# Expert slots of both MoE layers reduced from two 128-row tiles to one, with buffers, PSUM banks and semaphore counts restated through a tile-count constant

A Trainium2 kernel in raw Bass, reviewed for correctness before it was run.

## The reference

~~~python
import numpy as np
import jax
import jax.numpy as jnp
def _softmax(x, axis=-1):
    return jax.nn.softmax(x, axis=axis)
def _gelu(x):
    return jax.nn.gelu(x, approximate=True)
def _silu(x):
    return jax.nn.silu(x)
def _sigmoid(x):
    return jax.nn.sigmoid(x)
def _layernorm(x, axis=-1, eps=1e-05):
    m = jnp.mean(x, axis=axis, keepdims=True)
    v = jnp.var(x, axis=axis, keepdims=True)
    return (x - m) / jnp.sqrt(v + eps)
def _scatter_add(tgt, idx, src, axis=0):
    return tgt.at[idx].add(src)
def _segment_sum(src, seg, n):
    return jax.ops.segment_sum(src, seg, n)
kernel_name = 'mk_xattn_ffn_d2_seqx_r4_0787e5'
def setup_inputs(seed: int=0):
    np.random.seed(seed)
    _w = jnp.asarray
    def _rec_inputs():
        import jax
        import jax.numpy as jnp
        _rk = jax.random.key(seed)
        x = -0.0002928 + 1 * jax.random.normal(jax.random.fold_in(_rk, 1), (2, 1024, 256), jnp.float32)
        _lenS = 1024 - jax.random.randint(jax.random.fold_in(_rk, 7), (2,), 0, max(1, 1024 // 4) + 1, jnp.int32)
        _lenS2 = 77 - jax.random.randint(jax.random.fold_in(_rk, 8), (2,), 0, max(1, 77 // 4) + 1, jnp.int32)
        _ctx_1024P = jax.random.normal(jax.random.fold_in(_rk, 11), (2, 16, 256), jnp.float32)
        _ctx_1024c = jax.random.dirichlet(jax.random.fold_in(_rk, 511), 0.3 * jnp.ones((16,), jnp.float32), (2, 77))
        _ctx_1024t = jnp.einsum('bsk,bkd->bsd', _ctx_1024c, _ctx_1024P)
        _ctx_1024t = _ctx_1024t * jax.lax.rsqrt(jnp.mean(jnp.square(_ctx_1024t)) + 1e-12) * 0.953939
        ctx_1024 = -1.39393e-06 + 0.999914 * (_ctx_1024t + 0.3 * jax.random.normal(jax.random.fold_in(_rk, 611), (2, 77, 256), jnp.float32))
        return (x, ctx_1024)
    x, ctx_1024 = _rec_inputs()
    def _L0_xattn_setup():
        import jax, jax.numpy as jnp
        import numpy as np
        EPS = 1e-06
        def rmsnorm(x, scale):
            ms = jnp.mean(jnp.square(x), axis=-1, keepdims=True)
            return x * jax.lax.rsqrt(ms + EPS) * scale
        key = jax.random.key(seed)
        ks = jax.random.split(key, 8)
        B, Q, K, D, H, DH = (2, 512, 512, 256, 16, 64)
        s = 1.0 / np.sqrt(D)
        return {'inputs_q': jax.random.normal(ks[0], (B, Q, D), jnp.float32), 'inputs_kv': jax.random.normal(ks[1], (B, K, D), jnp.float32), 'Wq': jax.random.normal(ks[2], (D, H, DH), jnp.float32) * s, 'Wk': jax.random.normal(ks[3], (D, H, DH), jnp.float32) * s, 'Wv': jax.random.normal(ks[4], (D, H, DH), jnp.float32) * s, 'scale_q': jnp.ones((DH,), jnp.float32), 'scale_k': jnp.ones((DH,), jnp.float32), 'Wo': jax.random.normal(ks[5], (H, DH, D), jnp.float32) * (1.0 / np.sqrt(H * DH)), 'bo': jnp.zeros((D,), jnp.float32)}
    _L0_xattn_all = _L0_xattn_setup()
    _L0_xattn_in = {k: v for k, v in _L0_xattn_all.items() if k in ('Wq', 'Wk', 'Wv', 'scale_q', 'scale_k', 'Wo', 'bo')}
    del _L0_xattn_all
    def _L0_ffn_setup():
        import jax, jax.numpy as jnp
        import numpy as np
        D, H, E, K = (256, 256, 8, 2)
        def _moe(x, router_w, w_in, b_in, w_out, b_out):
            B, S, Dm = x.shape
            T = B * S
            x2 = x.reshape(T, Dm)
            logits = x2 @ router_w
            probs = jax.nn.softmax(logits, axis=-1)
            top_p, top_e = jax.lax.top_k(probs, K)
            flat_e = top_e.reshape(-1)
            flat_p = top_p.reshape(-1)
            tok = jnp.repeat(jnp.arange(T), K)
            order = jnp.argsort(flat_e)
            se, sp, st = (flat_e[order], flat_p[order], tok[order])
            xd = x2[st]
            N = xd.shape[0]
            h = jnp.zeros((N, H), x.dtype)
            for e in range(E):
                m = (se == e)[:, None]
                h = h + jnp.where(m, jax.nn.gelu(xd @ w_in[e] + b_in[e]), 0.0)
            y = jnp.zeros((N, Dm), x.dtype)
            for e in range(E):
                m = (se == e)[:, None]
                y = y + jnp.where(m, h @ w_out[e] + b_out[e], 0.0)
            y = y * sp[:, None]
            out = jnp.zeros((T, Dm), x.dtype).at[st].add(y)
            return out.reshape(B, S, Dm)
        key = jax.random.key(seed)
        ks = jax.random.split(key, 5)
        s = lambda k, shape, scale: jax.random.normal(k, shape, dtype=jnp.float32) * scale
        return {'input_batch': s(ks[0], (2, 128, D), 1.0), 'router_w': s(ks[1], (D, E), D ** (-0.5)), 'w_in': s(ks[2], (E, D, H), D ** (-0.5)), 'b_in': jnp.zeros((E, H), jnp.float32), 'w_out': s(ks[3], (E, H, D), H ** (-0.5)), 'b_out': jnp.zeros((E, D), jnp.float32)}
    _L0_ffn_all = _L0_ffn_setup()
    _L0_ffn_in = {k: v for k, v in _L0_ffn_all.items() if k in ('router_w', 'w_in', 'b_in', 'w_out', 'b_out')}
    del _L0_ffn_all
    def _L1_xattn_setup():
        import jax, jax.numpy as jnp
        import numpy as np
        D1, D2, D3 = (256, 256, 256)
        key = jax.random.key(seed)
        k1, k2, kw, kb = jax.random.split(key, 4)
        x1 = jax.random.normal(k1, (8, 512, D1), dtype=jnp.float32)
        x2 = jax.random.normal(k2, (8, 512, D2), dtype=jnp.float32)
        bound = 1.0 / np.sqrt(D1 + D2)
        W = jax.random.uniform(kw, (D3, D1 + D2), minval=-bound, maxval=bound, dtype=jnp.float32)
        b = jax.random.uniform(kb, (D3,), minval=-bound, maxval=bound, dtype=jnp.float32)
        return {'x1': x1, 'x2': x2, 'W': W, 'b': b}
    _L1_xattn_all = _L1_xattn_setup()
    _L1_xattn_in = {k: v for k, v in _L1_xattn_all.items() if k in ('W', 'b')}
    del _L1_xattn_all
    def _L1_ffn_setup():
        import jax, jax.numpy as jnp
        import numpy as np
        B, S, D, H, E, K = (4, 512, 256, 1024, 8, 2)
        key = jax.random.key(seed)
        ks = jax.random.split(key, 7)
        s_d = 1.0 / np.sqrt(D)
        s_h = 1.0 / np.sqrt(H)
        return {'x': jax.random.normal(ks[0], (B, S, D), dtype=jnp.float32), 'router_w': jax.random.uniform(ks[1], (E, D), jnp.float32, -s_d, s_d), 'router_b': jax.random.uniform(ks[2], (E,), jnp.float32, -s_d, s_d), 'w1': jax.random.uniform(ks[3], (E, H, D), jnp.float32, -s_d, s_d), 'b1': jax.random.uniform(ks[4], (E, H), jnp.float32, -s_d, s_d), 'w2': jax.random.uniform(ks[5], (E, D, H), jnp.float32, -s_h, s_h), 'b2': jax.random.uniform(ks[6], (E, D), jnp.float32, -s_h, s_h)}
    _L1_ffn_all = _L1_ffn_setup()
    _L1_ffn_in = {k: v for k, v in _L1_ffn_all.items() if k in ('router_w', 'router_b', 'w1', 'b1', 'w2', 'b2')}
    del _L1_ffn_all
    return {'x': x, 'ctx_1024': ctx_1024, 'L0_xattn_Wq': _L0_xattn_in['Wq'], 'L0_xattn_Wk': _L0_xattn_in['Wk'], 'L0_xattn_Wv': _L0_xattn_in['Wv'], 'L0_xattn_scale_q': _L0_xattn_in['scale_q'], 'L0_xattn_scale_k': _L0_xattn_in['scale_k'], 'L0_xattn_Wo': _L0_xattn_in['Wo'], 'L0_xattn_bo': _L0_xattn_in['bo'], 'L0_ffn_router_w': _L0_ffn_in['router_w'], 'L0_ffn_w_in': _L0_ffn_in['w_in'], 'L0_ffn_b_in': _L0_ffn_in['b_in'], 'L0_ffn_w_out': _L0_ffn_in['w_out'], 'L0_ffn_b_out': _L0_ffn_in['b_out'], 'L1_xattn_W': _L1_xattn_in['W'], 'L1_xattn_b': _L1_xattn_in['b'], 'L1_ffn_router_w': _L1_ffn_in['router_w'], 'L1_ffn_router_b': _L1_ffn_in['router_b'], 'L1_ffn_w1': _L1_ffn_in['w1'], 'L1_ffn_b1': _L1_ffn_in['b1'], 'L1_ffn_w2': _L1_ffn_in['w2'], 'L1_ffn_b2': _L1_ffn_in['b2']}
def reference(x, ctx_1024, L0_xattn_Wq, L0_xattn_Wk, L0_xattn_Wv, L0_xattn_scale_q, L0_xattn_scale_k, L0_xattn_Wo, L0_xattn_bo, L0_ffn_router_w, L0_ffn_w_in, L0_ffn_b_in, L0_ffn_w_out, L0_ffn_b_out, L1_xattn_W, L1_xattn_b, L1_ffn_router_w, L1_ffn_router_b, L1_ffn_w1, L1_ffn_b1, L1_ffn_w2, L1_ffn_b2):
    import jax
    import jax.numpy as jnp
    def _L0_xattn_ref(inputs_q, inputs_kv, Wq, Wk, Wv, scale_q, scale_k, Wo, bo):
        import jax, jax.numpy as jnp
        import numpy as np
        EPS = 1e-06
        def rmsnorm(x, scale):
            ms = jnp.mean(jnp.square(x), axis=-1, keepdims=True)
            return x * jax.lax.rsqrt(ms + EPS) * scale
        softmax_axis = -1
        q = jnp.einsum('bqd,dhe->bqhe', inputs_q, Wq)
        k = jnp.einsum('bkd,dhe->bkhe', inputs_kv, Wk)
        v = jnp.einsum('bkd,dhe->bkhe', inputs_kv, Wv)
        q = rmsnorm(q, scale_q)
        k = rmsnorm(k, scale_k)
        q = q / jnp.sqrt(jnp.asarray(q.shape[-1], q.dtype))
        attn = jnp.einsum('bqhe,bkhe->bhqk', q, k)
        attn = jax.nn.softmax(attn, axis=softmax_axis)
        x = jnp.einsum('bhqk,bkhe->bqhe', attn, v)
        out = jnp.einsum('bqhe,hed->bqd', x, Wo) + bo
        return out
    def _L0_ffn_ref(input_batch, router_w, w_in, b_in, w_out, b_out):
        import jax, jax.numpy as jnp
        import numpy as np
        D, H, E, K = (256, 256, 8, 2)
        def _moe(x, router_w, w_in, b_in, w_out, b_out):
            B, S, Dm = x.shape
            T = B * S
            x2 = x.reshape(T, Dm)
            logits = x2 @ router_w
            probs = jax.nn.softmax(logits, axis=-1)
            top_p, top_e = jax.lax.top_k(probs, K)
            flat_e = top_e.reshape(-1)
            flat_p = top_p.reshape(-1)
            tok = jnp.repeat(jnp.arange(T), K)
            order = jnp.argsort(flat_e)
            se, sp, st = (flat_e[order], flat_p[order], tok[order])
            xd = x2[st]
            N = xd.shape[0]
            h = jnp.zeros((N, H), x.dtype)
            for e in range(E):
                m = (se == e)[:, None]
                h = h + jnp.where(m, jax.nn.gelu(xd @ w_in[e] + b_in[e]), 0.0)
            y = jnp.zeros((N, Dm), x.dtype)
            for e in range(E):
                m = (se == e)[:, None]
                y = y + jnp.where(m, h @ w_out[e] + b_out[e], 0.0)
            y = y * sp[:, None]
            out = jnp.zeros((T, Dm), x.dtype).at[st].add(y)
            return out.reshape(B, S, Dm)
        return _moe(input_batch, router_w, w_in, b_in, w_out, b_out)
    def _L1_xattn_ref(x1, x2, W, b):
        import jax, jax.numpy as jnp
        import numpy as np
        D1, D2, D3 = (256, 256, 256)
        d1 = x1.shape[-1]
        W1 = W[:, :d1]
        W2 = W[:, d1:]
        part1 = jnp.einsum('bld,ed->ble', x1, W1)
        part2 = jnp.einsum('bld,ed->be', x2, W2) / x2.shape[1]
        return part1 + part2[:, None, :] + b
    def _L1_ffn_ref(x, router_w, router_b, w1, b1, w2, b2):
        import jax, jax.numpy as jnp
        import numpy as np
        B, S, D, H, E, K = (4, 512, 256, 1024, 8, 2)
        Bx, Sx, Dx = x.shape
        x_flat = x.reshape(-1, Dx)
        logits = x_flat @ router_w.T + router_b
        probs = jax.nn.softmax(logits, axis=-1)
        topk_prob, topk_idx = jax.lax.top_k(probs, K)
        y = jnp.zeros_like(x_flat)
        for e in range(E):
            gate = jnp.sum(jnp.where(topk_idx == e, topk_prob, 0.0), axis=-1)
            h = jax.nn.gelu(x_flat @ w1[e].T + b1[e])
            out = h @ w2[e].T + b2[e]
            y = y + gate[:, None] * out
        return y.reshape(Bx, Sx, Dx)
    x = x + _L0_xattn_ref(_layernorm(x, axis=-1), ctx_1024, L0_xattn_Wq, L0_xattn_Wk, L0_xattn_Wv, L0_xattn_scale_q, L0_xattn_scale_k, L0_xattn_Wo, L0_xattn_bo)
    x = x + _L0_ffn_ref(_layernorm(x, axis=-1), L0_ffn_router_w, L0_ffn_w_in, L0_ffn_b_in, L0_ffn_w_out, L0_ffn_b_out)
    x = x + _L1_xattn_ref(_layernorm(x, axis=-1), ctx_1024, L1_xattn_W, L1_xattn_b)
    x = x + _L1_ffn_ref(_layernorm(x, axis=-1), L1_ffn_router_w, L1_ffn_router_b, L1_ffn_w1, L1_ffn_b1, L1_ffn_w2, L1_ffn_b2)
    return x
_drawn_inputs = setup_inputs
def setup_inputs(seed=0):
    import zlib
    import numpy as np
    out = dict(_drawn_inputs(seed))
    spreads = {'L0_xattn_scale_q': (1.0, 0.2),
     'L0_xattn_scale_k': (1.0, 0.2),
     'L0_xattn_bo': (0.0, 0.1),
     'L0_ffn_b_in': (0.0, 0.304),
     'L0_ffn_b_out': (0.0, 0.1)}
    factors = {'L1_xattn_b': 2.947, 'L1_ffn_router_b': 6.667, 'L1_ffn_b1': 8.0, 'L1_ffn_b2': 8.0}
    for name, (base, spread) in spreads.items():
        noise = np.random.default_rng([zlib.crc32(name.encode()), seed]).standard_normal(out[name].shape)
        drawn = base * np.exp(spread * noise) if base else spread * noise
        out[name] = jnp.asarray(drawn.astype(out[name].dtype))
    for name, factor in factors.items():
        out[name] = (out[name] * factor).astype(out[name].dtype)
    return out
~~~

## The kernel before

This version passed the check below.

Parts that the change does not touch are left out, as marked.

~~~python
import math
from contextlib import ExitStack
import concourse.bass as bass
from concourse import mybir
F32, F16, I32, U32 = mybir.dt.float32, mybir.dt.float16, mybir.dt.int32, mybir.dt.uint32
ALU = mybir.AluOpType
ACT = mybir.ActivationFunctionType
AX = mybir.AxisListType
P = 128
RSQRT_SEED = 0x5F3759DF
def product(shape):
    r = 1
    for n in shape:
        r *= n
    return r
def carve(region, at, shape, dt):
    size = 2 if dt == F16 else 4
    end = at + product(shape) * size
    v = region[:, at // 4:(end + 3) // 4]
    if dt != F32:
        v = v.bitcast(dt)
    if len(shape) > 1:
# ... lines 23 to 25 left out
class LayerNorm:
    def __init__(self, n, sem, region, at, ps, D):
# ... lines 28 to 30 left out
        self.xT, at = carve(region, at, [2, 2 * D // P, P], F16)
        self.end = at
        self.var = sem(f"ln{n}_variance")
        self.full = sem(f"ln{n}_normed")
        self.rstd = sem(f"ln{n}_rstd") if n >= 2 else None
        self.hi = sem(f"ln{n}_hi")
        self.lo = sem(f"ln{n}_lo")
        self.tr = sem(f"ln{n}_transposed")
        self.cols = sem(f"ln{n}_columns")
class Moe:
    pass
def build(nc, x, ctx_t, wq, wk, wv, scale_q, scale_k, wo, bo, rw0, w_in0, b_in0, w_out0, b_out0,
          cw1_t, cw2_t, cb, rw1_t, rb1, w1_t, b1, w2_t, b2, out):
    T, D = x.shape
    DC = D // P
    NT = T // P
    NB = 2
    L = ctx_t.shape[1] // NB
    DH = scale_q.shape[0]
    HE = wq.shape[1]
    NH = HE // DH
    NP = NH // 2
    PW = 2 * L
    NS = NH * L
    KC = math.ceil(NS / P)
    E = rw0.shape[1]
    H0, H1 = w_in0.shape[2], w1_t.shape[2]
    SW = 2 * P
    NSLOT = (2 * T + E * (SW - 1)) // SW
    NQ = 2 * NSLOT
    WS = 64.0
    PS = 1024.0
    LN_EPS, RMS_EPS = 1e-5, 1e-6
    CH = 1024
    NEG = -3.0e38
    VW_FIRST = 12
    VW_STEP = 4
    AHEAD = 2
    RING = 4
    with ExitStack() as ctx:
        def sb(name, shape, dt):
            return ctx.enter_context(nc.sbuf_tensor(name, shape, dt))
        sems = {}
        def sem(name):
            if name not in sems:
                sems[name] = ctx.enter_context(nc.semaphore(name))
            return sems[name]
        W1R = sb("w1_region", [P, 16384], F32)
        W2R = sb("w2_region", [P, 16384], F32)
        WBR = sb("wb_region", [P, 8192], F32)
        X = sb("x_res", [P, NT, D], F32)
        SLR = sb("slot_region", [P, 4096], F32)
        STG = sb("staging", [P, 2, CH], F32)
        w1s, _ = carve(W1R, 0, [E * 2 * DC * H1], F16)
        w2s, _ = carve(W2R, 0, [E * 2 * (H1 // P) * D], F16)
        wb_in, at = carve(WBR, 0, [E * 2 * DC * H0], F16)
        wb_out, at = carve(WBR, at, [E * 2 * (H0 // P) * D], F16)
        PSUM = ctx.enter_context(nc.psum_tensor("banks", [P, 8, 512], F32))
        bank = [PSUM[:, i, :] for i in range(8)]
        def half(k, n):
            return bank[k][:, 256 * n:256 * n + 256].bitcast(F16).rearrange("p (a b) -> p a b", b=P)
        zt, at = carve(W1R, 0, [NP, NB, 2 * P + PW], F32)
        pb2, at = carve(W1R, at, [KC * P], F32)
        vwf, at = carve(W1R, at, [2, D], F32)
        onehot0, _ = carve(W1R, 32768, [2 * NT, P], F16)
        ln0 = LayerNorm(0, sem, W1R, at, half(0, 0), D)
        ln1 = LayerNorm(1, sem, W1R, ln0.end, half(0, 1), D)
        ctx_s, at = carve(W1R, ln1.end, [DC, NB * L], F32)
        cw2, at = carve(W1R, at, [DC, D], F32)
        cmb, at = carve(W1R, at, [DC, NB, P], F32)
        cmean, at = carve(W1R, at, [DC, NB], F32)
        cb_s, at = carve(W1R, at, [NB, D], F32)
        route0, _ = carve(W1R, ln1.end, [1600], F32)
        assert at <= 65536
        wk_s, at = carve(WBR, 0, [DC, HE], F32)
        wv_s, at = carve(WBR, at, [DC, HE], F32)
        wo_s, at = carve(WBR, at, [NP, D], F32)
        assert at <= 32768
        wq_h, at = carve(W2R, 0, [DC, HE], F16)
        wq_l, at = carve(W2R, at, [DC, HE], F16)
# ... lines 111 to 154 left out
        rows_dram = nc.dram_tensor("normed_rows", [T, 2 * D], F16).ap()
        y_dram = nc.dram_tensor("sorted_y", [NQ * P, D], F32).ap()
        y_token = nc.dram_tensor("token_y", [2 * (T + 1) + NQ * P, D], F32).ap()
# ... lines 158 to 163 left out
        PRE = len(chunks)
# ... lines 165 to 170 left out
        B_CH = len(chunks)
# ... lines 172 to 182 left out
        NCH = len(chunks)
        A_CH = 16
        LATE = 2 * (per // CH)
        def staged(k):
            hi = chunks[k][1]
            v = STG[:, k % 2, 0:product(hi.shape[1:])]
            if len(hi.shape) == 3:
                v = v.rearrange("p (a b) -> p a b", a=hi.shape[1])
            return v
        moes = []
        for layer, (H, wa, wb, b_s) in enumerate(((H0, wb_in, wb_out, b_in0_s), (H1, w1s, w2s, b1_s))):
            m = Moe()
            m.H, m.HC, m.wa, m.wb, m.b = H, H // P, wa, wb, b_s
            m.PARTS = 1 if layer == 0 else 2
            m.HH = m.HC // m.PARTS
            m.LAG = 2 - layer
            m.rows, at = carve(SLR, 0, [RING, 2, 2 * D], F16)
            m.xT, at = carve(SLR, at, [2, 2 * DC, SW], F16)
            m.y, at = carve(SLR, at, [2, 2, D], F32)
            if layer == 0:
                m.g, at = carve(W1R, 65536 - 8192, [2, m.HH, SW], F32)
                m.hh, at = carve(W1R, at, [2, m.HC, SW], F16)
                m.hl, at = carve(W1R, at, [2, m.HC, SW], F16)
                m.b2, _ = carve(W2R, 65536 - 8192, [E * D], F32)
            else:
                m.hh, at = carve(WBR, 0, [2, m.HC, SW], F16)
                m.hl, at = carve(WBR, at, [2, m.HC, SW], F16)
                m.g, at = carve(WBR, at, [2, m.HH, SW], F32)
                m.b2, at = carve(WBR, at, [E * D], F32)
                assert at <= 32768
            moes.append(m)
        NG_BUF = 3
        yg, at = carve(WBR, 0, [NG_BUF, 2, D], F32)
        ln2 = LayerNorm(2, sem, WBR, at, half(0, 0), D)
        ln3 = LayerNorm(3, sem, WBR, ln2.end, half(1, 0), D)
        onehot1, at = carve(SLR, 0, [2 * NT, P], F16)
        route1, at = carve(SLR, at, [1600], F32)
        assert ln3.end <= 24576 and at <= 16384
        yg1, _ = carve(WBR, 0, [6, 2, D], F32)
        behind = route1[:, 1040:1040 + NQ]
        routes = [route0, route1]
        onehots = [onehot0, onehot1]
        GP = 4
        groups = [(a, min(a + GP, KC)) for a in range(0, KC, GP)]
        NG = len(groups)
        score_banks = PSUM[:, 3:6, 0:6 * L].rearrange("p b (h k) -> p b h k", k=L)
        SSQ = bank[5][:, 320:320 + NH]
        LOG = bank[5][:, 400:400 + E]
        q_ps = PSUM[:, 1:3, :].rearrange("p b (j t) -> p (b j) t", t=P)
        o_ps = bank[0][:, 0:D]
        c_ps = bank[6][:, 0:D]
        FULL = NP // 3
        LAST = slice(FULL * 6, NH)
        def hidden(m, u):
            b = 1 + 2 * (u % 2)
            return PSUM[:, b:b + 2, :].rearrange("p b (c t) -> p (b c) t", t=SW)[:, 0:m.HH, :]
        block = ctx.enter_context(nc.Block())
        @block.sync
        def _(sp):
            def load(dst, src, name):
                sp.dma_start(dst, src).then_inc(sem(name), 16)
            def stage(k):
                if k >= 2:
# ... lines 246 to 248 left out
                if src is None:
                    n = DC * E
                    for layer, w in enumerate((rw0, rw1_t)):
                        sp.dma_start(STG[:, k % 2, layer * n:(layer + 1) * n].rearrange("p (c e) -> p c e", c=DC),
                                     w.rearrange("(c p) e -> p c e", p=P)).then_inc(
                            loaded if layer else sem("router_loaded"), 16)
                    return
                dst = STG[:, k % 2, 0:product(src.shape[1:])]
                if len(src.shape) == 3:
# ... lines 258 to 289 left out
            rows_v = rows_dram.rearrange("(t p) d -> t p d", p=P)
            def keep_rows(o, i):
                sp.wait_ge(o.lo, i + 1)
                sp.dma_start(rows_v[i], o.rows[:, i % 2, :]).then_inc(sem(f"rows_kept{o.n}_{i % 2}"), 16)
            stage(PRE)
            stage(PRE + 1)
            for i in range(NT):
                keep_rows(ln1, i)
                stage(PRE + 2 + i)
            yv = y_dram.rearrange("(j a p) d -> j p a d", a=2, p=P)
            def keep_y(layer, j):
                sp.wait_ge(sem(f"y_ready{layer}"), j + 1)
                sp.dma_start(yv[j], moes[layer].y[:, j % 2]).then_inc(sem(f"y_kept{layer}_{j % 2}"), 16)
            sp.wait_ge(sem("routed"), 1)
            load(moes[0].b2, b_out0.partition_broadcast(P), "b2_loaded0")
            for j in range(NSLOT + 4):
                if PRE + A_CH + 2 + j < NCH - LATE + 2:
                    stage(PRE + A_CH + 2 + j)
                if j >= 4:
                    keep_y(0, j - 4)
            for k in range(NCH - LATE + 2, NCH):
                stage(k)
            load(moes[1].b2, b2.partition_broadcast(P), "b2_loaded1")
            for i in range(NT):
                keep_rows(ln3, i)
            ov = out.rearrange("(t p) d -> p t d", p=P)
            for i in range(NT):
# ... lines 317 to 320 left out
        def _(pool):
# ... lines 322 to 394 left out
            for s in range(NT + 9):
# ... lines 396 to 402 left out
                for n in range(VW_FIRST + VW_STEP * s, min(NB * KC, VW_FIRST + VW_STEP * (s + 1))):
                    vw_lo(n)
                if s < PRE and s % 2 == 0:
                    split_lo(s)
                if 0 <= s - 4 < NT:
                    norm_weights(s - 4)
                if 0 <= s - 6 < NT and (PRE + s - 6) % 2 == 0:
                    split_lo(PRE + s - 6)
            def number_tokens(layer):
                at_q = routes[layer][:, 128:128 + NT * NQ].bitcast(F16).rearrange("p (n q) -> p n q", q=NQ)
                num = tokens[:, :, :].rearrange("p t c -> p (t c)")[:, :, None].to_broadcast([P, 2 * NT, NQ])
                pool.wait_ge(sem("tiles_hot"), layer + 1)
                g.tensor_tensor(at_q, at_q, num, ALU.mult).then_inc(sem("places"), 1)
            def gather_rows(layer, j):
                m = moes[layer]
                for a in range(2):
                    if j >= RING:
                        pool.wait_ge(sem(f"slot_tr{layer}"), j - RING + 1)
                    q = 2 * j + a
                    g.indirect_dma_start(
                        out=m.rows[:, j % RING, a, :], out_offset=None, in_=rows_dram,
                        in_offset=bass.IndirectOffsetOnAxis(ap=index[:, q:q + 1], axis=0)).then_inc(
                        sem(f"rows_gathered{layer}_{j % RING}"), 16)
            def slot_rows(layer):
                number_tokens(layer)
                pool.wait_ge(sem("routed"), layer + 1)
                for b in range(2):
                    pool.wait_ge(sem(f"rows_kept{1 + 2 * layer}_{b}"), 16 * (NT // 2))
                for j in range(AHEAD):
                    gather_rows(layer, j)
                if layer == 1:
                    pool.wait_ge(sem("back_ready"), 1)
                for j in range(NSLOT + 3 * layer):
                    if j + AHEAD < NSLOT:
                        gather_rows(layer, j + AHEAD)
                    if layer == 1 and j >= 3:
                        scatter_y(j - 3)
                    if layer == 0:
                        k = PRE + A_CH + j
                        if k < NCH - LATE and k % 2 == 0:
                            split_lo(k)
                if layer == 0:
                    for b in range(2):
                        pool.wait_ge(sem(f"y_kept0_{b}"), 16 * ((NSLOT + 1 - b) // 2))
            def gather_y(layer, i, ring):
                n = ring.shape[1]
                for c in range(2):
                    if i >= n:
                        pool.wait_ge(sem(f"y_used{layer}"), 2 * (i - n) + c + 1)
                    g.indirect_dma_start(
                        out=ring[:, i % n, c, :], out_offset=None, in_=y_dram,
                        in_offset=bass.IndirectOffsetOnAxis(ap=slots[:, i, c:c + 1], axis=0)).then_inc(
                        sem(f"y_gathered{layer}_{i % n}"), 16)
            def scatter_y(j):
                for a in range(2):
                    pool.wait_ge(sem("y_ready1"), j + 1)
                    q = 2 * j + a
                    g.indirect_dma_start(
                        out=y_token, out_offset=bass.IndirectOffsetOnAxis(ap=back[:, q:q + 1], axis=0),
                        in_=moes[1].y[:, j % 2, a, :], in_offset=None).then_inc(sem(f"y_kept1_{j % 2}"), 16)
            slot_rows(0)
            g.iota(behind, pattern=[[P, NQ]], base=2 * (T + 1), channel_multiplier=1,
                   allow_small_or_imprecise_dtypes=True).then_inc(sem("behind_ready"), 1)
            for s in range(NT + 5):
                if s < NT:
                    gather_y(0, s, yg)
                if 0 <= s - 2 < NT:
                    rstd(ln2, s - 2)
                if 0 <= s - 5 < NT:
                    rstd(ln3, s - 5)
                if 0 <= s - 2 < LATE and (NCH - LATE + s) % 2 == 0:
                    split_lo(NCH - LATE + s - 2)
            slot_rows(1)
        @block.scalar
        def _(act):
            s_ = nc.scalar
            def split_hi(k):
# ... lines 480 to 482 left out
                elif len(chunks[k][0].shape) == 4:
                    n = sum(1 for c in range(k % 2, k + 1, 2) if chunks[c][0] is not None and len(chunks[c][0].shape) == 4)
                    act.wait_ge(sem(f"chunk_part{k % 2}"), 16 * n)
                s_.activation(chunks[k][1], staged(k), ACT.Copy, scale=WS).then_inc(sem(f"chunk_hi{k % 2}"), 1)
                if k % 2 == 0:
                    act.wait_ge(sem("chunk_hi0"), k // 2 + 1)
                    s_.activation(staged(k), staged(k), ACT.Copy, scale=WS).then_inc(sem("chunk_scaled"), 1)
            for j in range(NP):
                act.wait_ge(sem("k_done"), j + 1)
# ... lines 492 to 508 left out
            def vw_hi(n):
# ... lines 510 to 512 left out
                s_.activation(vwf[:, n % 2, :], bank[6 + n % 2][:, 0:D], ACT.Copy, scale=WS)
                s_.activation(vw[:, n // KC, n % KC, 0, :], bank[6 + n % 2][:, 0:D], ACT.Copy, scale=WS).then_inc(
                    sem("vw_hi"), 1)
            def norm(o, i):
# ... lines 517 to 522 left out
            def norm_hi(o, i):
                act.wait_ge(o.full, i + 1)
                if i >= 2:
                    act.wait_ge(o.tr, i - 1)
                    if o.n in (1, 3):
                        act.wait_ge(sem(f"rows_kept{o.n}_{i % 2}"), 16 * (i // 2))
                s_.activation(o.rows[:, i % 2, 0:D], o.full32[:, i % 2, :], ACT.Copy).then_inc(o.hi, 1)
            def columns(o, i, user):
                act.wait_ge(o.tr, i + 1)
                if i >= 2:
                    act.wait_ge(sem(user), i - 1)
                s_.activation(o.xT[:, i % 2], o.ps, ACT.Copy).then_inc(o.cols, 1)
            def q_hi(i):
                act.wait_ge(sem("q_done"), i + 1)
# ... lines 537 to 539 left out
                if i >= 1:
                    act.wait_ge(sem("ssq_done"), i)
                s_.activation(qsq, q_ps, ACT.Square, scale=1.0 / WS).then_inc(sem("q_sq"), 1)
            def exp(i):
                act.wait_ge(sem("scores_scaled"), i + 1)
                v = pb[i % 3][:, 0:NS]
                s_.activation(v, v, ACT.Exp, scale=1.0 / (WS * WS)).then_inc(sem("exp_done"), 1)
            def pt_hi(i, n):
                a, b = groups[n]
# ... lines 549 to 588 left out
            def gelu(layer, j):
                m = moes[layer]
                for a in range(m.PARTS):
# ... lines 592 to 594 left out
                    s_.activation(v, v, ACT.Gelu_apprx_tanh).then_inc(sem("gelu"), 1)
                    act.wait_ge(sem("gelu"), NSLOT * layer + u + 1)
                    if j >= 2:
                        act.wait_ge(sem(f"slot_y{layer}"), j - 1)
                    s_.activation(m.hh[:, j % 2, a * m.HH:(a + 1) * m.HH, :], v, ACT.Copy).then_inc(
                        sem(f"h_hi{layer}"), 1)
            route(0)
            act.wait_ge(sem("gates_ready"), 1)
            for s in range(NSLOT + 1):
                if s < NSLOT and PRE + A_CH + s < NCH - LATE:
                    split_hi(PRE + A_CH + s)
                if s >= 1:
                    gelu(0, s - 1)
            act.wait_ge(sem("y_ready0"), NSLOT)
            for s in range(NT + 7):
                if 0 <= s - 3 < NT:
# ... lines 611 to 614 left out
                if 0 <= s - 6 < NT:
                    columns(ln3, s - 6, "logits_done1")
                if 0 <= s - 5 < NT:
                    norm(ln3, s - 5)
                    norm_hi(ln3, s - 5)
                if 0 <= s - 2 < LATE:
                    split_hi(NCH - LATE + s - 2)
            route(1)
            for j in range(NSLOT):
                gelu(1, j)
            for b in range(2):
                act.wait_ge(sem(f"y_kept1_{b}"), 32 * ((NSLOT + 1 - b) // 2))
            for i in range(NT):
                n = yg1.shape[1]
                if i >= n:
                    act.wait_ge(sem("y_used1"), 2 * (i - n + 1))
                for c in range(2):
                    row = c * (T + 1) + 1 + i * P
                    act.dma_start(yg1[:, i % n, c, :], y_token[row:row + P, :]).then_inc(sem(f"y_gathered1_{i % n}"), 16)
        @block.vector
        def _(dve):
# ... lines 636 to 642 left out
            link(v.tensor_tensor(sks[:, 2:3], sks[:, 0:1], sks[:, 1:2], ALU.mult))
            link(v.tensor_scalar(sks[:, 3:4], sks[:, 2:3], WS / math.sqrt(DH), None, ALU.mult))
            dve.wait_ge(sem("ctx_loaded"), 16)
            link(v.tensor_reduce(cmean, ctx_s.rearrange("p c (b k) -> p c b k", b=NB), axis=AX.X, op=ALU.add))
            v.tensor_scalar(cmb, cmean[:, :, :, None].to_broadcast([P, DC, NB, P]), 1.0 / L, None,
                            ALU.mult).then_inc(sem("mean_ready"), 1)
            for j in range(NP):
# ... lines 650 to 685 left out
            def k_lo():
                for h in range(2):
                    dve.wait_ge(sem("kb_hi"), h + 1)
                    rows = slice(h * DH, (h + 1) * DH)
                    v.tensor_tensor(kbl[rows, :, :, h, :], kf[rows].rearrange("p j (b k) -> p j b k", b=NB),
                                    kbh[rows, :, :, h, :], ALU.subtract).then_inc(sem("kb_ready"), 1)
            def split_lo(k):
                dve.wait_ge(sem("chunk_hi1"), k // 2 + 1)
# ... lines 694 to 744 left out
            def logits(layer, i):
                dve.wait_ge(sem(f"logits_done{layer}"), i + 1)
                if layer == 0:
                    v.tensor_scalar(lg[:, i, :], LOG, 1.0 / WS, None, ALU.mult).then_inc(sem("logits_read0"), 1)
                else:
                    if i == 0:
# ... lines 751 to 789 left out
            def route(layer):
# ... lines 791 to 833 left out
                link(v.tensor_tensor(base, tend, tiles, ALU.subtract))
                link(v.scalar_tensor_tensor(out=base, in0=base, scalar=float(SW), in1=start, op0=ALU.mult,
                                            op1=ALU.subtract))
                link(v.tensor_tensor(masked, incl, tot, ALU.subtract))
                link(v.tensor_tensor(et(masked), et(masked), base[:, :, None].to_broadcast([P, E, NT]), ALU.add))
                pos = cand
                link(v.tensor_tensor(te(pos), bank[7][:, 256:256 + NT * E].rearrange("p (t e) -> p t e", e=E),
                                     masked.rearrange("p (e t) -> p t e", e=E), ALU.add))
                both = r[:, P:3 * P].rearrange("p (c n) -> p c n", c=2)
                link(v.tensor_tensor(both, both, pos[:, None, :].to_broadcast([P, 2, NT * E]), ALU.mult))
                link(v.tensor_reduce(hot[:, 0:2 * NT].rearrange("p (c t) -> p c t", c=2),
                                     both.rearrange("p c (t e) -> p c t e", e=E), axis=AX.X, op=ALU.add))
# ... lines 846 to 850 left out
                link(v.tensor_copy(rr, hot[:, 0:2 * NT].bitcast(U32)))
                link(v.tensor_copy(qq, tot[:, 0:2 * NT].bitcast(U32)))
                at_q = r[:, 128:128 + NT * NQ].bitcast(F16).rearrange("p (n q) -> p n q", q=NQ)
                v.tensor_tensor(at_q, iota_r[:, None, 0:NQ].to_broadcast([P, 2 * NT, NQ]),
                                qq[:, :, None].to_broadcast([P, 2 * NT, NQ]), ALU.is_equal).then_inc(sem("tiles_hot"), 1)
                for half in range(2):
                    n = slice(half * NT, (half + 1) * NT)
                    v.tensor_tensor(onehots[layer][:, n, :], iota_r[:, None, :].to_broadcast([P, NT, P]),
                                    rr[:, n, None].to_broadcast([P, NT, P]), ALU.is_equal).then_inc(sem("rows_hot"), 1)
                ge_e = r[:, 1376:1376 + NSLOT * (E - 1)].rearrange("p (s e) -> p s e", e=E - 1)
                link(v.tensor_tensor(ge_e, iota_r[:, 0:NSLOT, None].to_broadcast([P, NSLOT, E - 1]),
                                     tend[:, None, 0:E - 1].to_broadcast([P, NSLOT, E - 1]), ALU.is_ge))
                es = r[:, 1540:1540 + NSLOT]
                link(v.tensor_reduce(es, ge_e, axis=AX.X, op=ALU.add))
                link(v.tensor_copy(expert[:, 0, :], es))
                link(v.tensor_scalar(expert[:, 1, :], es, float(2 * DC * moes[layer].H), None, ALU.mult))
                dve.wait_ge(sem("tokens_done"), layer + 1)
                sign, which = (r[:, k:k + NQ] for k in (1344, 1408))
                link(v.tensor_scalar(sign, bank[6][:, 0:NQ], 0.0, -2.0, ALU.is_lt, ALU.mult))
                link(v.scalar_tensor_tensor(out=which, in0=sign, scalar=1.0, in1=bank[6][:, 0:NQ], op0=ALU.add,
                                            op1=ALU.mult))
                v.tensor_scalar(index[:, :], which, -1.0, 0.0, ALU.add, ALU.max).then_inc(sem("routed"), 1)
# ... lines 873 to 880 left out
                link(v.tensor_reduce(best, te(ex), axis=AX.X, op=ALU.add))
                link(v.reciprocal(gates[:, 0, :], best))
                v.tensor_tensor(gates[:, 1, :], gates[:, 0, :], m2, ALU.mult).then_inc(sem("gates_ready"), 1)
                dve.wait_ge(sem("gates_ready"), layer + 1)
            def slot_cols(layer, j):
                m = moes[layer]
                dve.wait_ge(sem(f"slot_tr{layer}"), j + 1)
                if j >= 2:
                    dve.wait_ge(sem(f"slot_h{layer}"), m.PARTS * (j - 1))
                v.tensor_copy(m.xT[:, j % 2], bank[7 * (j % 2)].bitcast(F16).rearrange("p (c t) -> p c t", t=SW)).then_inc(
                    sem(f"slot_cols{layer}"), 1)
            def slot_bias(layer, j, a):
                m = moes[layer]
                u = m.PARTS * j + a
                if a == 0:
                    expert_of[j] = dve.value_load(expert[0:1, 0, j:j + 1], min_val=0, max_val=E - 1)
                dve.wait_ge(sem(f"slot_h{layer}"), u + 1)
                if u >= 2:
                    dve.wait_ge(sem(f"h_lo{layer}"), u - 1)
                bias = m.b[:, bass.ds(expert_of[j] * m.HC + a * m.HH, m.HH)]
                v.scalar_tensor_tensor(out=m.g[:, u % 2], in0=hidden(m, u), scalar=1.0 / WS,
                                       in1=bias[:, :, None].to_broadcast([P, m.HH, SW]),
                                       op0=ALU.mult, op1=ALU.add).then_inc(sem(f"h_biased{layer}"), 1)
            def slot_lo(layer, j, a):
                m = moes[layer]
                u = m.PARTS * j + a
                dve.wait_ge(sem(f"h_hi{layer}"), u + 1)
                c = slice(a * m.HH, (a + 1) * m.HH)
                v.tensor_tensor(m.hl[:, j % 2, c, :], m.g[:, u % 2], m.hh[:, j % 2, c, :], ALU.subtract).then_inc(
                    sem(f"h_lo{layer}"), 1)
            def slot_out(layer, j):
                m = moes[layer]
                dve.wait_ge(sem(f"slot_y{layer}"), j + 1)
                if j >= 2:
                    dve.wait_ge(sem(f"y_kept{layer}_{j % 2}"), 16 * (1 + layer) * (j // 2))
                b2 = m.b2[:, bass.ds(expert_of[j] * D, D)]
                v.scalar_tensor_tensor(out=m.y[:, j % 2], in0=PSUM[:, 5:7, 0:D], scalar=1.0 / WS,
                                       in1=b2[:, None, :].to_broadcast([P, 2, D]),
                                       op0=ALU.mult, op1=ALU.add).then_inc(sem(f"y_ready{layer}"), 1)
            expert_of = {}
            def slots_of(layer):
                dve.wait_ge(sem("b_in0_loaded" if layer == 0 else "b1_loaded"), 16)
                dve.wait_ge(sem(f"b2_loaded{layer}"), 16)
                m = moes[layer]
                for s in range(NSLOT + m.LAG + 2):
                    if 0 <= s - m.LAG - 2 < NSLOT:
                        slot_out(layer, s - m.LAG - 2)
                    if s < NSLOT:
                        slot_cols(layer, s)
                    for a in range(m.PARTS):
                        if 0 <= s - 1 < NSLOT:
                            slot_bias(layer, s - 1, a)
                    for a in range(m.PARTS):
                        if 0 <= s - m.LAG < NSLOT:
                            slot_lo(layer, s - m.LAG, a)
                    k = PRE + A_CH + s
                    if layer == 0 and k < NCH - LATE and k % 2:
                        split_lo(k)
            def combine(layer, i, ring):
# ... lines 940 to 976 left out
        def _(pe):
            t = nc.tensor
            def mm(o, a, b, start, stop):
                return t.matmul(o, a, b, start=start, stop=stop)
            def three(o, ah, al, bh, bl, first, last):
                mm(o, ah, bh, first, False)
                mm(o, ah, bl, False, False)
# ... lines 984 to 1031 left out
            def transposed(o, i):
                pe.wait_ge(o.lo, i + 1)
                if i >= 1:
                    pe.wait_ge(o.cols, i)
                for c in range(2 * DC):
                    last = t.transpose(o.ps[:, c, :], o.rows[:, i % 2, c * P:(c + 1) * P], ident_h[:, :])
                last.then_inc(o.tr, 1)
            def q_proj(i):
                pe.wait_ge(ln0.cols, i + 1)
                if i == 0:
                    pe.wait_ge(sem("chunk_lo0"), 1)
# ... lines 1043 to 1085 left out
            def attn(i):
                pe.wait_ge(sem("pt_lo"), NG * (i + 1))
                pe.wait_ge(ln0.cols, min(NT, i + 5))
                if i >= 2:
                    pe.wait_ge(ln1.cols, i - 1)
                if i >= 1:
                    pe.wait_ge(sem("attn_added"), i)
# ... lines 1093 to 1097 left out
            def logits(layer, o, i):
                pe.wait_ge(o.cols, i + 1)
                if i == 0:
                    pe.wait_ge(sem("chunk_lo0"), PRE // 2)
# ... lines 1102 to 1112 left out
            for s in range(NT + 9):
# ... lines 1114 to 1116 left out
                if 0 <= s - 1 < NT:
                    if s - 1 >= 5:
                        pe.wait_ge(sem("attn_added"), s - 5)
                    if s - 1 >= 7:
                        pe.wait_ge(ln1.cols, s - 7)
                    transposed(ln0, s - 1)
                if 0 <= s - 7 < NT:
                    pe.wait_ge(sem("attn_added"), min(NT, s - 5))
                    if s - 1 >= NT:
                        pe.wait_ge(ln0.cols, NT)
                    transposed(ln1, s - 7)
                if 0 <= s - 2 < NT:
# ... lines 1129 to 1141 left out
            def route(layer):
# ... lines 1143 to 1148 left out
                mm(bank[7][:, 256:256 + NT * E], before[:, :], hot, True, True).then_inc(sem("counts_done"), 1)
                at_q = r[:, 128:128 + NT * NQ].bitcast(F16).rearrange("p (n q) -> p n q", q=NQ)
                pe.wait_ge(sem("places"), layer + 1)
                for n in range(2 * NT):
                    if n % NT == 0:
                        pe.wait_ge(sem("rows_hot"), 2 * layer + n // NT + 1)
                    last = mm(bank[6][:, 0:NQ], onehots[layer][:, n, :], at_q[:, n, :], n == 0, n == 2 * NT - 1)
                last.then_inc(sem("tokens_done"), 1)
            weights_at = {}
            def slot_tr(layer, j):
                m = moes[layer]
                pe.wait_ge(sem(f"rows_gathered{layer}_{j % RING}"), 32 * (j // RING + 1))
                if j >= 2:
                    pe.wait_ge(sem(f"slot_cols{layer}"), j - 1)
                cols = bank[7 * (j % 2)].bitcast(F16).rearrange("p (c t) -> p c t", t=SW)
                for a in range(2):
                    for c in range(2 * DC):
                        last = t.transpose(cols[:, c, a * P:(a + 1) * P], m.rows[:, j % RING, a, c * P:(c + 1) * P],
                                           ident_h[:, :])
                last.then_inc(sem(f"slot_tr{layer}"), 1)
            def slot_up(layer, j):
                m = moes[layer]
                per = DC * m.H
                e = weights_at[j]
                pe.wait_ge(sem(f"slot_cols{layer}"), j + 1)
                xT = m.xT[:, j % 2]
                for a in range(m.PARTS):
                    u = m.PARTS * j + a
                    if u >= 2:
                        pe.wait_ge(sem(f"h_biased{layer}"), u - 1)
                    ps = hidden(m, u)
                    for hc in range(m.HH):
                        for dc in range(DC):
                            o = dc * m.H + (a * m.HH + hc) * P
                            last = three(ps[:, hc, :], m.wa[:, bass.ds(e + o, P)], m.wa[:, bass.ds(e + (per + o), P)],
                                         xT[:, dc, :], xT[:, DC + dc, :], dc == 0, dc == DC - 1)
                    last.then_inc(sem(f"slot_h{layer}"), 1)
            def slot_down(layer, j):
                m = moes[layer]
                per = DC * m.H
                e = weights_at[j]
                pe.wait_ge(sem(f"h_lo{layer}"), m.PARTS * (j + 1))
                if j >= 1:
                    pe.wait_ge(sem(f"y_ready{layer}"), j)
                for hc in range(m.HC):
                    wh = m.wb[:, bass.ds(e + hc * D, D)]
                    wl = m.wb[:, bass.ds(e + (per + hc * D), D)]
                    for a in range(2):
                        c = slice(a * P, (a + 1) * P)
                        last = three(bank[5 + a][:, 0:D], m.hh[:, j % 2, hc, c], m.hl[:, j % 2, hc, c], wh, wl,
                                     hc == 0, hc == m.HC - 1)
                last.then_inc(sem(f"slot_y{layer}"), 1)
            def slots_of(layer):
                m = moes[layer]
                pe.wait_ge(sem("routed"), layer + 1)
                n = B_CH if layer == 0 else NCH
                pe.wait_ge(sem("chunk_lo0"), n // 2)
                pe.wait_ge(sem("chunk_lo1"), n // 2)
                for s in range(NSLOT + m.LAG + 1):
                    if s < NSLOT:
                        weights_at[s] = pe.value_load(expert[0:1, 1, s:s + 1], min_val=0, max_val=(E - 1) * 2 * DC * m.H)
                        slot_tr(layer, s)
                    if 0 <= s - 1 < NSLOT:
                        slot_up(layer, s - 1)
                    if 0 <= s - m.LAG - 1 < NSLOT:
                        slot_down(layer, s - m.LAG - 1)
            def linear(i):
                pe.wait_ge(ln2.cols, i + 1)
                if i >= 1:
                    pe.wait_ge(sem("linear_added"), i)
                xT = ln2.xT[:, i % 2]
                for dc in range(DC):
                    three(c_ps, xT[:, dc, :], xT[:, DC + dc, :], wc[:, 0, dc, :], wc[:, 1, dc, :], dc == 0, False)
                for n in range(2):
                    last = mm(c_ps, ident_h[:, :], ctx_bias[:, i // (NT // NB), n, :], False, n == 1)
# ... lines 1224 to 1236 left out
def kernel(**inputs):
# ... lines 1238 to 1241 left out
    D = a["x"].shape[-1]
    P_ = 128
    E = a["L0_ffn_b_in"].shape[0]
# ... lines 1245 to 1273 left out
    args = [nc.dram_tensor(k, v.shape, mybir.dt.from_np(v.dtype), kind="ExternalInput").ap() for k, v in arrays.items()]
    out = nc.dram_tensor("out", arrays["x"].shape, F32, kind="ExternalOutput").ap()
# ... lines 1276 to 1279 left out
~~~

## The change

The change makes the number of 128-row tiles in an expert slot a constant `A` and sets it to 1, so a slot covers 128 sorted rows instead of 256 and less padding is computed per expert. Slot buffers, PSUM views, gather and scatter loops and semaphore thresholds are rewritten in terms of `A`. With smaller slots the second layer handles its whole hidden width in one part with a lag of 2, and the down projection alternates between banks 5 and 6. The routing scratch and the slot region are refitted to the new slot count.

~~~diff
--- before.py
+++ after.py
@@ -54,11 +54,12 @@
     NS = NH * L
     KC = math.ceil(NS / P)
     E = rw0.shape[1]
     H0, H1 = w_in0.shape[2], w1_t.shape[2]
-    SW = 2 * P
+    A = 1
+    SW = A * P
     NSLOT = (2 * T + E * (SW - 1)) // SW
-    NQ = 2 * NSLOT
+    NQ = A * NSLOT
     WS = 64.0
     PS = 1024.0
     LN_EPS, RMS_EPS = 1e-5, 1e-6
     CH = 1024
@@ -78,9 +79,9 @@
         W1R = sb("w1_region", [P, 16384], F32)
         W2R = sb("w2_region", [P, 16384], F32)
         WBR = sb("wb_region", [P, 8192], F32)
         X = sb("x_res", [P, NT, D], F32)
-        SLR = sb("slot_region", [P, 4096], F32)
+        SLR = sb("slot_region", [P, 3648], F32)
         STG = sb("staging", [P, 2, CH], F32)
         w1s, _ = carve(W1R, 0, [E * 2 * DC * H1], F16)
         w2s, _ = carve(W2R, 0, [E * 2 * (H1 // P) * D], F16)
         wb_in, at = carve(WBR, 0, [E * 2 * DC * H0], F16)
@@ -192,14 +193,14 @@
         moes = []
         for layer, (H, wa, wb, b_s) in enumerate(((H0, wb_in, wb_out, b_in0_s), (H1, w1s, w2s, b1_s))):
             m = Moe()
             m.H, m.HC, m.wa, m.wb, m.b = H, H // P, wa, wb, b_s
-            m.PARTS = 1 if layer == 0 else 2
+            m.PARTS = A if layer else 1
             m.HH = m.HC // m.PARTS
-            m.LAG = 2 - layer
-            m.rows, at = carve(SLR, 0, [RING, 2, 2 * D], F16)
+            m.LAG = 3 - m.PARTS
+            m.rows, at = carve(SLR, 0, [RING, A, 2 * D], F16)
             m.xT, at = carve(SLR, at, [2, 2 * DC, SW], F16)
-            m.y, at = carve(SLR, at, [2, 2, D], F32)
+            m.y, at = carve(SLR, at, [2, A, D], F32)
             if layer == 0:
                 m.g, at = carve(W1R, 65536 - 8192, [2, m.HH, SW], F32)
                 m.hh, at = carve(W1R, at, [2, m.HC, SW], F16)
                 m.hl, at = carve(W1R, at, [2, m.HC, SW], F16)
@@ -216,9 +217,9 @@
         ln2 = LayerNorm(2, sem, WBR, at, half(0, 0), D)
         ln3 = LayerNorm(3, sem, WBR, ln2.end, half(1, 0), D)
         onehot1, at = carve(SLR, 0, [2 * NT, P], F16)
         route1, at = carve(SLR, at, [1600], F32)
-        assert ln3.end <= 24576 and at <= 16384
+        assert ln3.end <= 24576 and at <= 4 * 3648
         yg1, _ = carve(WBR, 0, [6, 2, D], F32)
         behind = route1[:, 1040:1040 + NQ]
         routes = [route0, route1]
         onehots = [onehot0, onehot1]
@@ -232,8 +233,13 @@
         o_ps = bank[0][:, 0:D]
         c_ps = bank[6][:, 0:D]
         FULL = NP // 3
         LAST = slice(FULL * 6, NH)
+        def slot_columns(j):
+            return bank[7 * (j % 2)].bitcast(F16)[:, 0:2 * DC * SW].rearrange("p (c t) -> p c t", t=SW)
+        def slot_banks(j):
+            b = 5 if A == 2 else 5 + j % 2
+            return PSUM[:, b:b + A, 0:D]
         def hidden(m, u):
             b = 1 + 2 * (u % 2)
             return PSUM[:, b:b + 2, :].rearrange("p b (c t) -> p (b c) t", t=SW)[:, 0:m.HH, :]
         block = ctx.enter_context(nc.Block())
@@ -295,9 +301,9 @@
             stage(PRE + 1)
             for i in range(NT):
                 keep_rows(ln1, i)
                 stage(PRE + 2 + i)
-            yv = y_dram.rearrange("(j a p) d -> j p a d", a=2, p=P)
+            yv = y_dram.rearrange("(j a p) d -> j p a d", a=A, p=P)
             def keep_y(layer, j):
                 sp.wait_ge(sem(f"y_ready{layer}"), j + 1)
                 sp.dma_start(yv[j], moes[layer].y[:, j % 2]).then_inc(sem(f"y_kept{layer}_{j % 2}"), 16)
             sp.wait_ge(sem("routed"), 1)
@@ -414,12 +420,12 @@
                 pool.wait_ge(sem("tiles_hot"), layer + 1)
                 g.tensor_tensor(at_q, at_q, num, ALU.mult).then_inc(sem("places"), 1)
             def gather_rows(layer, j):
                 m = moes[layer]
-                for a in range(2):
+                for a in range(A):
                     if j >= RING:
                         pool.wait_ge(sem(f"slot_tr{layer}"), j - RING + 1)
-                    q = 2 * j + a
+                    q = A * j + a
                     g.indirect_dma_start(
                         out=m.rows[:, j % RING, a, :], out_offset=None, in_=rows_dram,
                         in_offset=bass.IndirectOffsetOnAxis(ap=index[:, q:q + 1], axis=0)).then_inc(
                         sem(f"rows_gathered{layer}_{j % RING}"), 16)
@@ -453,11 +459,11 @@
                         out=ring[:, i % n, c, :], out_offset=None, in_=y_dram,
                         in_offset=bass.IndirectOffsetOnAxis(ap=slots[:, i, c:c + 1], axis=0)).then_inc(
                         sem(f"y_gathered{layer}_{i % n}"), 16)
             def scatter_y(j):
-                for a in range(2):
+                for a in range(A):
                     pool.wait_ge(sem("y_ready1"), j + 1)
-                    q = 2 * j + a
+                    q = A * j + a
                     g.indirect_dma_start(
                         out=y_token, out_offset=bass.IndirectOffsetOnAxis(ap=back[:, q:q + 1], axis=0),
                         in_=moes[1].y[:, j % 2, a, :], in_offset=None).then_inc(sem(f"y_kept1_{j % 2}"), 16)
             slot_rows(0)
@@ -622,9 +628,9 @@
             route(1)
             for j in range(NSLOT):
                 gelu(1, j)
             for b in range(2):
-                act.wait_ge(sem(f"y_kept1_{b}"), 32 * ((NSLOT + 1 - b) // 2))
+                act.wait_ge(sem(f"y_kept1_{b}"), 16 * A * ((NSLOT + 1 - b) // 2))
             for i in range(NT):
                 n = yg1.shape[1]
                 if i >= n:
                     act.wait_ge(sem("y_used1"), 2 * (i - n + 1))
@@ -856,9 +862,9 @@
                 for half in range(2):
                     n = slice(half * NT, (half + 1) * NT)
                     v.tensor_tensor(onehots[layer][:, n, :], iota_r[:, None, :].to_broadcast([P, NT, P]),
                                     rr[:, n, None].to_broadcast([P, NT, P]), ALU.is_equal).then_inc(sem("rows_hot"), 1)
-                ge_e = r[:, 1376:1376 + NSLOT * (E - 1)].rearrange("p (s e) -> p s e", e=E - 1)
+                ge_e = r[:, 752:752 + NSLOT * (E - 1)].rearrange("p (s e) -> p s e", e=E - 1)
                 link(v.tensor_tensor(ge_e, iota_r[:, 0:NSLOT, None].to_broadcast([P, NSLOT, E - 1]),
                                      tend[:, None, 0:E - 1].to_broadcast([P, NSLOT, E - 1]), ALU.is_ge))
                 es = r[:, 1540:1540 + NSLOT]
                 link(v.tensor_reduce(es, ge_e, axis=AX.X, op=ALU.add))
@@ -886,9 +892,9 @@
                 m = moes[layer]
                 dve.wait_ge(sem(f"slot_tr{layer}"), j + 1)
                 if j >= 2:
                     dve.wait_ge(sem(f"slot_h{layer}"), m.PARTS * (j - 1))
-                v.tensor_copy(m.xT[:, j % 2], bank[7 * (j % 2)].bitcast(F16).rearrange("p (c t) -> p c t", t=SW)).then_inc(
+                v.tensor_copy(m.xT[:, j % 2], slot_columns(j)).then_inc(
                     sem(f"slot_cols{layer}"), 1)
             def slot_bias(layer, j, a):
                 m = moes[layer]
                 u = m.PARTS * j + a
@@ -911,12 +917,12 @@
             def slot_out(layer, j):
                 m = moes[layer]
                 dve.wait_ge(sem(f"slot_y{layer}"), j + 1)
                 if j >= 2:
-                    dve.wait_ge(sem(f"y_kept{layer}_{j % 2}"), 16 * (1 + layer) * (j // 2))
+                    dve.wait_ge(sem(f"y_kept{layer}_{j % 2}"), 16 * (A if layer else 1) * (j // 2))
                 b2 = m.b2[:, bass.ds(expert_of[j] * D, D)]
-                v.scalar_tensor_tensor(out=m.y[:, j % 2], in0=PSUM[:, 5:7, 0:D], scalar=1.0 / WS,
-                                       in1=b2[:, None, :].to_broadcast([P, 2, D]),
+                v.scalar_tensor_tensor(out=m.y[:, j % 2], in0=slot_banks(j), scalar=1.0 / WS,
+                                       in1=b2[:, None, :].to_broadcast([P, A, D]),
                                        op0=ALU.mult, op1=ALU.add).then_inc(sem(f"y_ready{layer}"), 1)
             expert_of = {}
             def slots_of(layer):
                 dve.wait_ge(sem("b_in0_loaded" if layer == 0 else "b1_loaded"), 16)
@@ -1156,13 +1162,13 @@
                 last.then_inc(sem("tokens_done"), 1)
             weights_at = {}
             def slot_tr(layer, j):
                 m = moes[layer]
-                pe.wait_ge(sem(f"rows_gathered{layer}_{j % RING}"), 32 * (j // RING + 1))
+                pe.wait_ge(sem(f"rows_gathered{layer}_{j % RING}"), 16 * A * (j // RING + 1))
                 if j >= 2:
                     pe.wait_ge(sem(f"slot_cols{layer}"), j - 1)
-                cols = bank[7 * (j % 2)].bitcast(F16).rearrange("p (c t) -> p c t", t=SW)
-                for a in range(2):
+                cols = slot_columns(j)
+                for a in range(A):
                     for c in range(2 * DC):
                         last = t.transpose(cols[:, c, a * P:(a + 1) * P], m.rows[:, j % RING, a, c * P:(c + 1) * P],
                                            ident_h[:, :])
                 last.then_inc(sem(f"slot_tr{layer}"), 1)
@@ -1187,16 +1193,16 @@
                 m = moes[layer]
                 per = DC * m.H
                 e = weights_at[j]
                 pe.wait_ge(sem(f"h_lo{layer}"), m.PARTS * (j + 1))
-                if j >= 1:
-                    pe.wait_ge(sem(f"y_ready{layer}"), j)
+                if j >= 3 - A:
+                    pe.wait_ge(sem(f"y_ready{layer}"), j - 2 + A)
                 for hc in range(m.HC):
                     wh = m.wb[:, bass.ds(e + hc * D, D)]
                     wl = m.wb[:, bass.ds(e + (per + hc * D), D)]
-                    for a in range(2):
+                    for a in range(A):
                         c = slice(a * P, (a + 1) * P)
-                        last = three(bank[5 + a][:, 0:D], m.hh[:, j % 2, hc, c], m.hl[:, j % 2, hc, c], wh, wl,
+                        last = three(slot_banks(j)[:, a, :], m.hh[:, j % 2, hc, c], m.hl[:, j % 2, hc, c], wh, wl,
                                      hc == 0, hc == m.HC - 1)
                 last.then_inc(sem(f"slot_y{layer}"), 1)
             def slots_of(layer):
                 m = moes[layer]
~~~

## The check

The check is the build for the chip, then a run in the instruction-level simulator with its race detector on. The run must end, and the outputs must be finite and agree with the reference within bounds. The ways it can end:

A. it passes
B. a data race: two accesses to the same memory (SBUF, PSUM or DRAM) that nothing orders, a PSUM bank conflict among them
C. a semaphore race: a wait that different increments can meet, or an increment or clear that is not ordered with a wait and can change what the wait sees
D. deadlock or hang: instructions wait on each other for ever, whether the build finds the cycle, the simulator stops, or the run times out
E. NaN or inf turns up in an output or on the way
F. wrong values: finite, but they differ from the reference by more than the check allows
G. a read of memory that was never written or still holds another tile's data, or an access out of bounds
H. the build refuses the kernel: no space, an operand or instruction that the hardware rules do not allow, or a check of the builder such as low-precision accumulation
I. the chip stops the program with an error

## The review, before the run

**Sizes.** T = 2048, E = 8 and SW = 128, so NSLOT = 5112 // 128 = 39 (was 23) and NQ = 39 (was 46). Layer 1 now has PARTS = 1, HH = 8 and LAG = 2.

**Least trusted place: the WBR layout in layer 1.** `m.hh`, `m.hl`, `m.g` and `m.b2` are carved one after the other, so halving SW moves everything behind them.
- Before: hh 0–8192, hl to 16384, g to 24576, b2 at 24576–32768.
- After: hh 0–4096, hl to 8192, g to 16384, b2 at 16384–24576.

The same region holds `yg`, `ln2` and `ln3` while the layer-0 results are combined.
- `yg` takes 3·2·256·4 = 6144 bytes.
- Each LayerNorm has `xT` (2048). It also has `rows` and `full32`, whose carves are not shown but which must be 2048 each from their use.
- `ln2` is then 6144–12288 and `ln3` is 12288–18432, with `xT` last at 16384–18432.

The unchanged `assert ln3.end <= 24576` guarded the old start of b2. It still holds, but b2 now begins at 16384, on top of `ln3.xT`.

**What orders these accesses.** The sync queue issues `load(moes[1].b2, b2.partition_broadcast(P), "b2_loaded1")` after the last `stage(k)` and before `keep_rows(ln3, i)`.
- That stage only waits for a staging buffer, which Pool and the vector engine free once the scalar engine has split it in the first steps of its combine loop.
- From s = 6 the scalar engine runs `columns(ln3, s - 6, "logits_done1")`. It writes `o.xT` after waiting on `o.tr` and the logits semaphore, never on `b2_loaded1`.
- PE reads the same bytes for the layer-1 logits after `o.cols`, never after a wait on `b2_loaded1`.
- The only visible wait on `b2_loaded1` is in the vector engine's `slots_of(1)`, much later.

The DMA write of b2 and the ACT writes and PE reads of `ln3.xT` are therefore unordered. The Trainium skill's DMA page says data has landed only at the full completion count, and nobody here waits for it. The values would suffer too: the first 2048 bytes of b2 are the biases of experts 0 and 1, or else the router inputs are overwritten.

**Checked and found safe.**
- Slot transposes: `slot_columns` uses 512 F16 elements, half of bank 0 or bank 7. Reuse is held by `slot_cols` at j-1.
- Hidden banks: 8·128 fp32 fills exactly two banks. Reuse is held by `h_biased` at u-1.
- Down projection: bank 5 + j%2 was last used by slot j-2. `y_ready` ≥ j-1 covers its read.
- Gathers: one per slot, 16·A·(j//4+1), RING 4, guarded by `slot_tr`.
- y writes: 20 and 19 per parity; both final waits use (39+1-b)//2. The layer-1 scatter count is 16·A per slot.
- LAG = 2 in layer 1 is the schedule layer 0 already ran. Pool's scatter of j-3 needs only gathers already issued, so there is no cycle.
- `yg1` (0–12288) now also covers part of `g`, but it is loaded after all `y_kept1`.
- SLR: slot buffers total 8192 bytes, so they overlap only `onehot1`. Gathers into it wait for `routed`, which follows PE's last read. `route1` ends at 14592 = 4·3648.

**Doubtful but secondary.**
- `ge_e` now spans 752–1025. `at_q` ends exactly at 752, so those two do not overlap. Up to 864 was overwritten by the old `at_q`. Columns 864–1025 depend on lines not shown; a live `ex` or maximum there would give wrong gates.
- `es` ends at 1579 and `behind` starts at 1040, so both fit.
- An SLR carve in lines not shown could exceed the shrunk region.

Odd NQ leaves F16 rows 2-byte aligned, which is legal for SBUF reads.

**Chances.** A 6%, B 79%, C 1%, D 2%, E 1%, F 7%, G 2%, H 2%, I 0%.

Forecast: B.

## The result

The version failed with a data race.

~~~text
RaceCondition: Single-core race (core 0)
WRITE(wb_region) without proper synchronization with prior op WRITE(wb_region) that updates b2_loaded1 to 16, but this WRITE only waited on b2_loaded1 >= 0. The prior op is SDMA packets on HWDGE queue of SP (qSPDynamicHW) engines 0,1,2,3,4,5,6,7,8,9,10,11,12,13,14,15 (#128 on engine 0).
Prior Instruction I-280 :  SP DMACopy out=[dt.float32@wb_region_set+4096:[[8192, 128], [1, 2048]]] in=[dt.float32@b2_set:[[0, 128], [1, 2048]]] queue=qSPDynamicHW mode=Copy oob_is_err=True cce_op=AluOpType.bypass single_packet=False ant_dge_precooked=True  update:S[b2_loaded1]+=16
Current Instruction I-2521 : ACT Activation wait:S[ln3_transposed]>=1 out=[dt.float16@wb_region_set+8192:[[16384, 128], [1, 512]]] in=[dt.float16@banks_set+1024:[[8192, 128], [1, 512]], 0, 1, 0] func=ActivationFunctionType.Copy  update:S[ln3_columns]++1
~~~

## The repair

A later version passed the same check. Against the failing version:

~~~diff
--- before.py
+++ after.py
@@ -203,20 +203,20 @@
             if layer == 0:
                 m.g, at = carve(W1R, 65536 - 8192, [2, m.HH, SW], F32)
                 m.hh, at = carve(W1R, at, [2, m.HC, SW], F16)
                 m.hl, at = carve(W1R, at, [2, m.HC, SW], F16)
                 m.b2, _ = carve(W2R, 65536 - 8192, [E * D], F32)
             else:
                 m.hh, at = carve(WBR, 0, [2, m.HC, SW], F16)
                 m.hl, at = carve(WBR, at, [2, m.HC, SW], F16)
                 m.g, at = carve(WBR, at, [2, m.HH, SW], F32)
-                m.b2, at = carve(WBR, at, [E * D], F32)
-                assert at <= 32768
+                assert at <= 24576
+                m.b2, _ = carve(WBR, 24576, [E * D], F32)
             moes.append(m)
         NG_BUF = 3
         yg, at = carve(WBR, 0, [NG_BUF, 2, D], F32)
         ln2 = LayerNorm(2, sem, WBR, at, half(0, 0), D)
         ln3 = LayerNorm(3, sem, WBR, ln2.end, half(1, 0), D)
         onehot1, at = carve(SLR, 0, [2 * NT, P], F16)
         route1, at = carve(SLR, at, [1600], F32)
         assert ln3.end <= 24576 and at <= 4 * 3648
         yg1, _ = carve(WBR, 0, [6, 2, D], F32)
~~~

## Why

**The fault.** In layer 1, `m.hh`, `m.hl`, `m.g` and `m.b2` were carved one behind the other from the start of `WBR`. With `A = 1`, `SW` fell from 256 to 128 and every offset behind `m.hh` moved.
- Before: `m.hh` ended at byte 8192, `m.hl` at 16384 and `m.g` at 24576, so `m.b2` held 24576–32768.
- After: `m.hh` ends at 4096 and `m.hl` at 8192. `m.g` is [2, 8, 128] fp32, 8192 bytes, and ends at 16384, so `m.b2` holds 16384–24576.

While layer 0 is combined, the same region also holds `yg`, `ln2` and `ln3`. `yg` takes 6144 bytes and each LayerNorm another 6144, with `xT` carved last. That puts `ln3.xT` at 16384–18432. The line `assert ln3.end <= 24576` still passed with 18432. Its bound was the old start of `m.b2`, and nothing tied the number to the new one.

**How the message comes about.** The tool prints both addresses.
- The SP DMA writes float32 elements from 4096 on, 2048 of them. That is bytes 16384–24576, the whole of `m.b2`.
- The ACT instruction writes float16 elements from 8192 on, 512 of them. That is bytes 16384–17408, `ln3.xT` buffer 0. Its input starts at float16 element 1024 of the banks, byte 2048, which is bank 1 and so `half(1, 0)`.
- Its wait is `ln3_transposed>=1`, so it is `columns(ln3, 0, "logits_done1")`, run at s = 6 of the scalar engine's combine loop.

The SP queue issues `load(moes[1].b2, b2.partition_broadcast(P), "b2_loaded1")` before `keep_rows(ln3, i)`, but issue order is not completion. ACT reaches `columns` by waiting on `o.tr` and, from i = 2, on the logits semaphore. For the reported write, at i = 0, neither leads back to `b2_loaded1`, hence "only waited on b2_loaded1 >= 0". The visible wait on that semaphore is in the vector engine's `slots_of(1)`, after the combine phase.

**The repair.** `m.b2, _ = carve(WBR, 24576, [E * D], F32)` puts the biases back at 24576–32768. That is above `ln3.end` and ends exactly at the region's 32768 bytes. This line removes the overlap, so it cures the fault and does not merely quiet the checker. The old `assert ln3.end <= 24576` guards the right boundary again.

The moved line `assert at <= 24576` only checks at build time that `m.g` does not end above the pinned address. With 16384 it changes nothing in this build.

A wait on `b2_loaded1` in front of `columns` would be the wrong cure (not run). It would order the two writes, but `ln3.xT` would then overwrite biases that `slot_out` reads later.

The repair touches nothing else, and the repaired version passed. The counts over `A`, the alternating banks 5 and 6, the moved `ge_e` and the smaller `SLR` therefore carried no fault that this check finds.

**Not settled.** The tool's message names one pair. PE's reads of `ln3.xT` for the logits, and the second `xT` buffer, overlap `m.b2` by the same arithmetic but were not reported. How far apart in time the DMA and the ACT write fall is not shown.

## On a chip

Yes, on the code: two live buffers share bytes 16384–18432, so the later write destroys the earlier data. If `m.b2` lands first, `ln3.xT` overwrites the biases of experts 0 and 1; if it lands between the column copy and PE's reads, the layer-1 router gets wrong inputs. The Trainium skill's DMA page says that data is known to have landed only at the full completion count, which the column copy never waits for; no chip run is shown.

## The review in hindsight

The review was right, in letter and in cause. The deciding step was to recompute every layer-1 offset in `WBR` with the new `SW`, lay out the other tenants of the region in the same bytes, and see that `assert ln3.end <= 24576` "still holds, but b2 now begins at 16384, on top of `ln3.xT`". It then looked for a wait on `b2_loaded1` along the path of ACT and PE and found none. Both addresses and the missing wait appear in the tool's message.

One link rests on less than it claims. "That stage only waits for a staging buffer" and "in the first steps of its combine loop" describe the body of `stage` and the size of `LATE`, neither of which is fully printed. `norm_hi(ln3, 2)` waits for `rows_kept3_0`, whose DMA the SP queue issues behind the load of `m.b2`, so from i = 2 the column copies follow the issue of that load; the reported copy, at i = 0, has no such wait on its path.

The two doubts it ranked second, `ge_e` at columns 752–1025 and a possible `SLR` carve beyond the shrunk region, are closed, as far as this check goes, by the repaired version passing with those lines unchanged.

## What to carry to other kernels

When a size constant shrinks, recompute the start of every buffer carved by a running offset, and compare it with all other tenants of that region that are alive at the same time. A smaller buffer can pull its successor down onto a neighbour. An assert against a literal can keep passing when the thing it protected has moved, so write the bound from the buffer's actual start, or pin that start. For a DMA issued early, check first that no other buffer still in use shares its destination bytes: a wait on the completion semaphore orders the accesses but does not keep both contents. Check also that each engine that uses the loaded bytes waits on that semaphore, or on a later increment of an engine that has waited on it.
